# A change to a kernel

A Trainium2 kernel in raw Bass. Each change is traced through the code before it is run; then its result is given, and at the end why.

## The inputs

From the reference program:

~~~python
kernel_name = 'mk_xattn_ffn_d1_seqx_r4_2b3bef'
~~~

The reference program's inputs, by name, type and shape:

~~~text
x: float32 [8, 512, 512]
ctx_2048: float32 [8, 1601, 512]
L0_xattn_wq: float32 [512, 512]
L0_xattn_bq: float32 [512]
L0_xattn_wkv: float32 [1024, 512]
L0_xattn_bkv: float32 [1024]
L0_xattn_wp: float32 [512, 512]
L0_xattn_bp: float32 [512]
L0_ffn_w_gate: float32 [512, 8]
L0_ffn_wi_0: float32 [8, 512, 256]
L0_ffn_wi_1: float32 [8, 512, 256]
L0_ffn_wo: float32 [8, 256, 512]
~~~

## The kernel

This version passes the check below. Parts that the changes do not touch are left out, as marked.

~~~python
import itertools
from contextlib import ExitStack, contextmanager
import concourse.bass as bass
from concourse import mybir
F32 = mybir.dt.float32
F16 = mybir.dt.float16
BF16 = mybir.dt.bfloat16
I32 = mybir.dt.int32
U32 = mybir.dt.uint32
ALU = mybir.AluOpType
ACT = mybir.ActivationFunctionType
AX = mybir.AxisListType
P = 128
B, N, C = 8, 512, 512
M = 1601
H, DH = 16, 32
E, TOPK, FF = 8, 2, 256
# ... lines 18 to 24 left out
WSCALE = 64.0
# ... lines 26 to 29 left out
def phase(nc):
    with ExitStack() as held:
        sems = []
        def sem(name):
            sems.append(held.enter_context(nc.semaphore(name)))
            return sems[-1]
        with nc.Block() as block:
            yield block, sem
        for s in sems:
            nc.gpsimd.sem_clear(s)
        nc.all_engine_barrier()
class Steps:
    def __init__(self, eng, sem):
        self.eng, self.sem, self.n = eng, sem, 0
# ... lines 44 to 47 left out
def sbuf(nc, held, name, shape, dt):
    return held.enter_context(nc.sbuf_tensor(name, shape, dt))
def banks(nc, held, names, dt=F32):
    n = 512 if dt == F32 else 1024
    return [held.enter_context(nc.psum_tensor(x, [P, n], dt)) for x in names]
# ... lines 53 to 62 left out
        def _(pool):
            pool.memset(k["ones"][:, :], 1.0).then_inc(filled, 1)
            pool.wait_ge(filled, 1)
            pool.affine_select(out=k["id32"][:, :], in_=k["ones"][:, :], compare_op=ALU.is_equal, fill=0.0,
                               base=0, pattern=[[-1, P]], channel_multiplier=1).then_inc(cut, 1)
        @block.vector
        def _(dve):
            dve.wait_ge(cut, 1)
            dve.tensor_copy(k["id16"][:, :], k["id32"][:, :])
            dve.tensor_copy(k["idb"][:, :], k["id32"][:, :])
    return k
def quantize_weight(nc, k, tag, w, w_t, s_row=None, s_col=None):
    with ExitStack() as held, phase(nc) as (block, sem):
# ... lines 76 to 84 left out
        loaded, step, quantized, spread, turned, rowed = (
            sem(x) for x in ("w_loaded", "w_step", "w_quantized", "w_spread", "w_turned", "w_rowed"))
        @block.sync
        def _(sp):
            sp.dma_start(w_n[:, :, :], w.rearrange("(t p) c -> p t c", p=P)).then_inc(loaded, 16)
# ... lines 90 to 113 left out
        def _(pe):
            pe.wait_ge(spread, 1)
            for t in range(CC):
                last = pe.matmul(ps_s[:, t * P:(t + 1) * P], k["ones"][:, :], diag[:, t, :], start=True, stop=True)
            last.then_inc(rowed, 1)
            pe.wait_ge(quantized, 1)
            for half in range(2):
                for c in range(2 * half, 2 * half + 2):
                    for t in range(CC):
                        at = (c % 2) * C + t * P
                        last = pe.transpose(ps_t[half][:, at:at + P], w_q[:, t, c * P:(c + 1) * P], k["idb"][:, :])
                last.then_inc(turned, 1)
def split_kv_weight(nc, wkv_t, wkv):
    with ExitStack() as held, phase(nc) as (block, sem):
        raw = sbuf(nc, held, "kv_raw", [P, CC, 2 * C], F32)
        loaded, high = sem("kv_loaded"), sem("kv_high")
        @block.sync
        def _(sp):
            for c in range(CC):
                sp.dma_start(raw[:, c, :], wkv_t[c * P:(c + 1) * P, :]).then_inc(loaded, 16)
        @block.vector
        def _(dve):
            dve.wait_ge(loaded, 16 * CC)
            for c in range(CC):
                dve.tensor_scalar(wkv[:, 0, c, :], raw[:, c, :], WSCALE, None, ALU.mult).then_inc(high, 1)
            for c in range(CC):
                dve.wait_ge(high, c + 1)
                dve.scalar_tensor_tensor(out=wkv[:, 1, c, :], in0=raw[:, c, :], scalar=WSCALE,
                                         in1=wkv[:, 0, c, :], op0=ALU.mult, op1=ALU.subtract)
# ... lines 143 to 145 left out
    done(dve.scalar_tensor_tensor(out=tmp, in0=var, scalar=EPS, in1=tmp, op0=ALU.add, op1=ALU.mult))
    done(dve.tensor_scalar(tmp, tmp, -0.5, 1.5, ALU.mult, ALU.add))
    done(dve.tensor_tensor(rstd, rstd, tmp, ALU.mult))
ROUNDS = 4
# ... lines 150 to 165 left out
TT = B * N // P
TILES = 72
# ... lines 168 to 173 left out
    kind, _, r = job
# ... lines 175 to 193 left out
        self.table = {}
# ... lines 195 to 288 left out
def attention_pass(nc, k, t):
    plan = Plan()
    with phase(nc) as (block, sem):
# ... lines 292 to 305 left out
        xn_out = [sem(f"a_xn_out{n}") for n in range(2)]
# ... lines 307 to 320 left out
        def context_low(eng, b, n):
# ... lines 322 to 325 left out
            eng.tensor_tensor(t["ctx"][:, 1, c, a:e], t["ctx_raw"][p % NRAW][:, 0:e - a], t["ctx"][:, 0, c, a:e],
                              ALU.subtract).then_inc(ctx_split, 1)
        @block.sync
        def _(sp):
# ... lines 330 to 353 left out
            for s in range(FIRST, END):
                for b, _ in plan.at("q_load", s):
# ... lines 356 to 358 left out
                    sp.dma_start(t["xm"][:, :, :],
                                 t["x"][b * N:(b + 1) * N, :].rearrange("(t p) c -> p t c", p=P)).then_inc(q_in, 16)
# ... lines 361 to 371 left out
                for b, _ in plan.at("sx_load", s):
# ... lines 373 to 375 left out
                    sp.dma_start(t["sx_row"][:, :],
                                 t["sx"][b * N:(b + 1) * N][None, :].to_broadcast([P, N])).then_inc(sx_in, 16)
                for b, kb in plan.at("q_store", s):
# ... lines 379 to 382 left out
                    sp.dma_start(t["q_full"][kb, :, b * N:(b + 1) * N], t["xm"][:, kb, :]).then_inc(q_out[i % 2], 16)
# ... lines 384 to 388 left out
                for b, m in plan.at("x2_store", s):
                    sp.wait_ge(x2_ready, b * QT + m + 1)
                    sp.dma_start(token_rows(t["x2"], b, m), t["o_full"][b % 2][:, m, :]).then_inc(x2_out[m], 16)
                for b, m in plan.at("xn_store", s):
# ... lines 393 to 399 stand in the diff
        def _(pe):
            def do_scores(s):
                v, j, g = s // SLOTS, s % SLOTS // GROUPS, s % GROUPS
# ... lines 403 to 540 left out
        def _(act):
            def exponentials(s):
# ... lines 543 to 548 left out
                act.activation(t["p"][s % NP][0:r, 0:len(tiles) * N], t["ps_s"][s % 2][0:r, 0:len(tiles) * N],
                               ACT.Exp, scale=float(DH) ** -0.5 / WSCALE).then_inc(shifted, 1)
# ... lines 551 to 573 left out
            def context_high(b, n):
# ... lines 575 to 580 left out
                act.copy(t["ctx"][:, 0, c, a:e], t["ctx_raw"][p % NRAW][:, 0:e - a]).then_inc(ctx_high, 1)
            for s in range(FIRST, END):
# ... lines 583 to 603 left out
                for b, m in plan.at("q_turned", s):
# ... lines 605 to 608 left out
                    act.copy(t["xq_t"][:, :, m * P:(m + 1) * P],
                             bank(job)[:, :].bitcast(BF16)[:, 0:C].rearrange("p (c n) -> p c n", c=CC)).then_inc(freed(job), 1)
# ... lines 611 to 624 left out
                for b, m in plan.at("turned", s):
# ... lines 626 to 630 left out
                    act.copy(t["oq_t"][:, :, :],
                             bank(job)[:, :].bitcast(BF16)[:, 0:C].rearrange("p (c n) -> p c n", c=CC)).then_inc(freed(job), 1)
# ... lines 633 to 637 left out
                for b, m in plan.at("high", s):
                    i = b * QT + m
                    act.wait_ge(centred, i + 1)
                    if i >= 2:
                        act.wait_ge(xn_out[i % 2], 16 * (i // 2))
# ... lines 643 to 645 left out
                for b, m in plan.at("xn_copy", s):
# ... lines 647 to 649 left out
                    if i >= 2:
                        wait_matmuls(act, ("gate", (i - 2) // QT, (i - 2) % QT))
                    act.copy(t["xn_t"][i % 2][:, :, :, :].rearrange("p s c n -> p (s c n)"),
                             bank(job)[:, :].bitcast(F16)).then_inc(freed(job), 1)
        @block.vector
        def _(dve):
            done = Steps(dve, dve_step)
            def low_probabilities(s):
# ... lines 658 to 662 left out
                high = full.bitcast(BF16).rearrange("p (n two) -> p n two", two=2)[:, :, 1]
# ... lines 664 to 775 left out
                    dve.scalar_tensor_tensor(out=t["xn_parts"][i % 2][:, 1, :], in0=t["o_full"][b % 2][:, m, :],
                                             scalar=t["rstd"][:, m:m + 1], in1=t["xn_parts"][i % 2][:, 0, :],
                                             op0=ALU.mult, op1=ALU.subtract).then_inc(xn_low, 1)
# ... lines 779 to 847 left out
        sb = lambda name, shape, dt=F32: sbuf(nc, held, "a_" + name, shape, dt)
# ... lines 849 to 861 left out
        t["xn_parts"] = [sb(f"xn_parts{n}", [P, 2, C], F16) for n in range(2)]
# ... lines 863 to 874 left out
def judge_range(nc, k, t):
    with ExitStack() as held, phase(nc) as (block, sem):
        sb = lambda name, shape: sbuf(nc, held, "j_" + name, shape, F32)
# ... lines 878 to 898 left out
        def _(pe):
            pe.wait_ge(ready, 1)
            pe.matmul(ps[0:1, 0:1], fit[:, :], k["ones"][:, 0:1], start=True, stop=True).then_inc(summed, 1)
def attention_with_maximum(nc, k, t):
    ROUNDS = [range(0, 8), range(8, KT)]
    with ExitStack() as held:
        sb = lambda name, shape: sbuf(nc, held, "g_" + name, shape, F32)
# ... lines 906 to 920 left out
        with nc.Fori(0, B) as b, nc.Fori(0, NBLK) as kb, phase(nc) as (block, sem):
# ... lines 922 to 929 left out
            def _(sp):
                sp.dma_start(ctx[:, :, :], t["ctx_t"][bass.ds(b, 1), :, :].rearrange("a (c p) n -> p (a c) n", p=P)).then_inc(loaded, 16)
                for n in range(2):
                    sp.dma_start(w[:, n, :, :], t["wkv_t"][:, bass.ds(kb * P + n * C, P)].rearrange("(c p) f -> p c f", p=P)).then_inc(loaded, 16)
                with nc.allow_non_contiguous_dma(reason="one bias for each partition"):
                    sp.dma_start(bk[:, :], t["bkv"][bass.ds(kb * P, P)].rearrange("(p a) -> p a", a=1)).then_inc(loaded, 16)
                sp.dma_start(bv[:, :], t["bkv"][bass.ds(kb * P + C, P)][None, :].to_broadcast([P, P])).then_inc(loaded, 16)
                with nc.allow_non_contiguous_dma(reason="one bias for each partition"):
                    sp.dma_start(bq[:, :], t["bq_in"][bass.ds(kb * P, P)].rearrange("(p a) -> p a", a=1)).then_inc(loaded, 16)
                sp.dma_start(q_t[:, :], t["q_full"][bass.ds(kb, 1), :, bass.ds(b * N, N)].rearrange("a p n -> (a p) n")).then_inc(loaded, 16)
                sp.wait_ge(biased, 1)
                sp.dma_start(t["o"][bass.ds(b * N, N), bass.ds(kb * P, P)].rearrange("(t p) c -> p t c", p=P), out[:, :, :]).then_inc(stored, 16)
                sp.wait_ge(stored, 16)
# ... lines 943 to 985 left out
            def _(act):
                for i in range(len(STEPS)):
                    act.wait_ge(topped, i + 1)
                    if i > 0:
                        act.wait_ge(turned, 2 * i)
                        act.wait_ge(normed, i)
                    act.activation(prob[:, :], ps_s[:, 0:M], ACT.Exp, bias=top[:, 0:1], scale=scale,
                                   accum_out=total[:, 0:1]).then_inc(raised, 1)
# ... lines 994 to 1031 left out
def project_outputs(nc, k, t):
    with ExitStack() as held:
        sb = lambda name, shape, dt=F32: sbuf(nc, held, "u_" + name, shape, dt)
        o, xin, x2 = ([sb(f"{x}{n}", [P, QT, C]) for n in range(2)] for x in ("o", "xin", "x2"))
        oy, y, xn = sb("oy", [P, QT, C]), sb("y", [P, QT, C]), sb("xn", [P, QT, C])
        oq = [sb(f"oq{n}", [P, QT, C], BF16) for n in range(2)]
        oqt = sb("oqt", [P, CC, N], BF16)
        parts = [sb(f"parts{n}", [P, QT, 2, C], F16) for n in range(2)]
# ... lines 1040 to 1048 left out
        with nc.Fori(0, B // ROUNDS) as i, phase(nc) as (block, sem):
# ... lines 1050 to 1054 left out
            o_in, x_in, x2_out, xn_out = (
                [sem(f"u_{x}{n}") for n in range(2)] for x in ("o_in", "x_in", "x2_out", "xn_out"))
            @block.sync
            def _(sp):
                rows = lambda a, n: a[bass.ds(i * (ROUNDS * N) + n * N, N), :].rearrange("(t p) c -> p t c", p=P)
                def load(n):
# ... lines 1061 to 1063 left out
                    sp.dma_start(o[n % 2][:, :, :], rows(t["o"], n)).then_inc(o_in[n % 2], 16)
                    sp.dma_start(xin[n % 2][:, :, :], rows(t["x"], n)).then_inc(x_in[n % 2], 16)
                load(0)
                load(1)
                for n in range(ROUNDS):
                    sp.wait_ge(x2_ready, QT * (n + 1))
                    sp.dma_start(rows(t["x2"], n), x2[n % 2][:, :, :]).then_inc(x2_out[n % 2], 16)
                    if n + 2 < ROUNDS:
# ... lines 1072 to 1078 stand in the diff
            @block.gpsimd
            def _(pool):
                def add_bias(n):
                    pool.wait_ge(x_in[n % 2], 16 * (n // 2 + 1))
                    pool.tensor_tensor(xin[n % 2][:, :, :], xin[n % 2][:, :, :],
                                       t["bp_row"][:, None, :].to_broadcast([P, QT, C]), ALU.add).then_inc(biased, 1)
                add_bias(0)
                for n in range(ROUNDS):
# ... lines 1087 to 1096 left out
                    pool.wait_ge(high, n + 1)
                    pool.tensor_tensor(parts[n % 2][:, :, 1, :], xn[:, :, :], parts[n % 2][:, :, 0, :],
                                       ALU.subtract).then_inc(split, 1)
            @block.scalar
            def _(act):
# ... lines 1102 to 1107 left out
                for n in range(ROUNDS):
# ... lines 1109 to 1113 left out
                    if n >= 1:
                        act.wait_ge(split, n)
# ... lines 1116 to 1120 left out
                    if n >= 2:
                        act.wait_ge(xn_out[n % 2], 16 * (n // 2))
                    act.copy(parts[n % 2][:, :, 0, :], xn[:, :, :]).then_inc(high, 1)
                    for g in range(4):
                        act.wait_ge(xn_turned, 4 * n + g + 1)
                        if n >= 1 and g == 0:
                            act.wait_ge(gated, n)
# ... lines 1128 to 1130 left out
            def _(dve):
                done = Steps(dve, step)
                def quantize(n):
# ... lines 1134 to 1143 left out
                    dve.tensor_scalar(oq[n % 2][:, :, :], o[n % 2][:, :, :], ROUND, None, ALU.subtract).then_inc(quantized, 1)
                def read_logits(n):
                    dve.wait_ge(gated, n + 1)
# ... lines 1147 to 1177 left out
            def _(pe):
# ... lines 1179 to 1198 left out
                for n in range(ROUNDS):
                    if n + 1 < ROUNDS:
                        project(n + 1)
                    for g in range(4):
                        if g == 0:
                            pe.wait_ge(high, n + 1)
                        if g == 2:
                            pe.wait_ge(split, n + 1)
# ... lines 1207 to 1217 left out
                    for m in range(QT):
                        for part in range(2):
                            for c in range(CC):
                                last = pe.matmul(ps_g[:, m * 2 * E:(m + 1) * 2 * E],
                                                 parts_t[:, part, c, m * P:(m + 1) * P], t["gate"][:, c, :],
# ... lines 1223 to 1228 stand in the diff
        raw = [sbuf(nc, held, f"e_raw{n}", [P, 2, 2 * FF], F32) for n in range(PIECES)]
        loaded = [sem(f"e_loaded{n}") for n in range(PIECES)]
        high, split = sem("e_high"), sem("e_split")
        def weight_piece(e, n, part):
            return t["wi"][:, e, part, 2 * n:2 * n + 2, :] if n < 2 else t["wo"][:, e, part, :, :]
        sb = lambda name, shape, dt=F32: sbuf(nc, held, "r_" + name, shape, dt)
        best = sb("best", [P, TT, 8])
        index = sb("index", [P, TT, 8], U32)
        chosen = sb("chosen", [P, TOPK, TT])
# ... lines 1238 to 1242 left out
        gap, ratio, first = (sb(n, [P, TT]) for n in ("gap", "ratio", "first"))
        pos, where_f, where, within_f, within = (
            sb("pos", [P, TOPK, TT]), sb("where_f", [P, TOPK, TT]), sb("where", [P, TOPK, TT], F16),
            sb("within_f", [P, TOPK, TT]), sb("within", [P, TOPK, TT], F16))
        w_high = sb("w_high", [P, TOPK, TT], F16)
        w_low = sb("w_low", [P, TOPK, TT], F16)
# ... lines 1249 to 1260 stand in the diff
        tile_i = sb("tile_i", [1, TILES], I32)
        tile_f = sb("tile_f", [1, TILES])
        passed = sb("passed", [1, TILES, E])
        of_tile = sb("of_tile", [1, TILES])
        before = sb("before", [P, P])
        before_b = sb("before_b", [P, P], BF16)
        ones_b = sb("ones_b", [P, P], BF16)
        ps_before, ps_total, ps_table = banks(nc, held, ["r_pb", "r_pt", "r_ps"])
        made, spread, step, hot_ready, summed, gap_ready, ratio_ready, tile_ready, listed = (
            sem("r_" + n) for n in ("made", "spread", "step", "hot_ready", "summed", "gap_ready", "ratio_ready",
                                    "tile_ready", "listed"))
        marked = [sem(f"r_marked{c}") for c in range(TOPK)]
        @block.gpsimd
        def _(pool):
            pool.iota(experts_i[:, :], [[1, E]], base=0, channel_multiplier=0)
            pool.iota(tile_i[:, :], [[1, TILES]], base=0, channel_multiplier=0)
            pool.iota(lane_i[:, :, :], [[1, P]], base=0, channel_multiplier=0)
            pool.iota(number_i[:, :, :], [[1, TILES]], base=0, channel_multiplier=0)
            pool.iota(block_i[:, :], [[1, TT]], base=0, channel_multiplier=0)
            pool.iota(row_i[:, :], [[1, 1]], base=1, channel_multiplier=1)
            pool.affine_select(out=before[:, :], in_=k["ones"][:, :], compare_op=ALU.is_gt, fill=0.0, base=0,
                               pattern=[[1, P]], channel_multiplier=-1).then_inc(made, 1)
        @block.sync
        def _(sp):
            for e in range(E):
                for n in range(PIECES):
                    if e >= 1:
                        sp.wait_ge(split, PIECES * (e - 1) + n + 1)
                    for h in range(2):
                        if n < 2:
                            sp.dma_start(raw[n][:, :, h * FF:(h + 1) * FF],
                                         (t["wi_0"], t["wi_1"])[h][e, n * 2 * P:(n + 1) * 2 * P, :]
                                         .rearrange("(c p) f -> p c f", p=P)).then_inc(loaded[n], 16)
                        else:
                            sp.dma_start(raw[n][:, h, :], t["w_out"][e, h * P:(h + 1) * P, :]).then_inc(loaded[n], 16)
        @block.scalar
        def _(act):
            def high_pieces(experts):
                for e in experts:
                    for n in range(PIECES):
# ... lines 1301 to 1314 stand in the diff
        def _(pe):
            pe.wait_ge(hot_ready, 1)
            flat = any_hot_b[:, :, :].rearrange("p t e -> p (t e)")
            pe.matmul(ps_before[:, 0:TT * E], before_b[:, :], flat, start=True, stop=True)
            pe.matmul(ps_total[:, 0:TT * E], ones_b[:, :], flat, start=True, stop=True).then_inc(summed, 1)
# ... lines 1320 to 1326 stand in the diff
        @block.vector
        def _(dve):
            done = Steps(dve, step)
            pieces = iter([(e, n) for e in range(E) for n in range(PIECES)])
            def low_pieces(count):
                flat = lambda a: a.rearrange("p a b -> p (a b)")
                for e, n in itertools.islice(pieces, count):
                    dve.wait_ge(high, PIECES * e + n + 1)
                    dve.scalar_tensor_tensor(out=flat(weight_piece(e, n, 1)), in0=flat(raw[n][:, :, :]),
                                             scalar=WSCALE, in1=flat(weight_piece(e, n, 0)), op0=ALU.mult,
                                             op1=ALU.subtract).then_inc(split, 1)
# ... lines 1338 to 1343 left out
            dve.tensor_tensor(gap[:, :], best[:, :, 1], best[:, :, 0], ALU.subtract).then_inc(gap_ready, 1)
# ... lines 1345 to 1379 left out
            done(dve.tensor_tensor(starts[:, :], e_src[:, :], tiles[:, :], ALU.subtract))
            done(dve.tensor_scalar(base[:, :], starts[:, :], float(P), None, ALU.mult))
            done(dve.tensor_tensor(place[:, :, :], src[:, :, :], total[:, :, :], ALU.subtract))
            done(dve.tensor_tensor(place[:, :, :], place[:, :, :], base[:, None, :].to_broadcast([P, TT, E]), ALU.add))
            done(dve.tensor_tensor(flat(place), flat(place), ps_before[:, 0:TT * E], ALU.add))
            low_pieces(2)
            for c in range(TOPK):
# ... lines 1387 to 1393 stand in the diff
            dve.tensor_copy(where[:, :, :], where_f[:, :, :])
            done(dve.scalar_tensor_tensor(out=within_f[:, :, :], in0=where_f[:, :, :], scalar=float(-P), in1=pos[:, :, :],
                                          op0=ALU.mult, op1=ALU.add))
            dve.tensor_copy(within[:, :, :], within_f[:, :, :])
            dve.wait_ge(ratio_ready, 1)
            done(dve.tensor_scalar(first[:, :], ratio[:, :], 1.0, None, ALU.add))
            done(dve.reciprocal(first[:, :], first[:, :]))
            dve.tensor_copy(t["weights"][:, 0, :], first[:, :])
            done(dve.tensor_tensor(t["weights"][:, 1, :], ratio[:, :], first[:, :], ALU.mult))
# ... lines 1403 to 1420 stand in the diff
            done(dve.tensor_reduce(of_tile[:, :], passed[:, :, :], AX.X, ALU.add))
            done(dve.tensor_scalar(of_tile[:, :], of_tile[:, :], -1.0, None, ALU.add))
# ... lines 1423 to 1429 stand in the diff
                                          op0=ALU.mult, op1=ALU.add))
# ... lines 1431 to 1456 stand in the diff
        @block.gpsimd
# ... lines 1458 to 1474 stand in the diff
                sp.wait_ge(y_out[n], 16 * (TILES // NY))
        @block.tensor
        def _(pe):
            def turn_x(n):
# ... lines 1479 to 1486 stand in the diff
                pe.wait_ge(x_copied, n + 1)
                if n >= 2:
                    pe.wait_ge(multiplied, n - 1)
                for m in range(TERMS * CC):
                    c, term = m // TERMS, m % TERMS
                    x_part, w_part = (0, 1, 0)[term], (0, 0, 1)[term]
                    last = pe.matmul(ps_h[n % 2][:, :], xt[n % 2][:, x_part, c, :],
                                     t["wi"][:, bass.ds(e, 1), w_part, c, :].rearrange("p a f -> p (a f)"),
                                     start=(m == 0), stop=(m == TERMS * CC - 1))
                last.then_inc(hidden, 1)
            def turn_inner(n):
                pe.wait_ge(split, n + 1)
# ... lines 1499 to 1506 left out
            def produce(n, e):
                pe.wait_ge(i_copied, n + 1)
                if n >= 2:
                    pe.wait_ge(y_ready, n - 1)
# ... lines 1511 to 1519 left out
            for n in range(TILES + 2):
# ... lines 1521 to 1525 left out
                if n + 1 < TILES:
# ... lines 1527 to 1529 left out
        @block.scalar
        def _(act):
            def finish(n):
# ... lines 1533 to 1538 stand in the diff
                act.wait_ge(hidden, n + 1)
                act.activation(gate[n % 2][:, :], ps_h[n % 2][:, 0:FF], ACT.Silu, scale=1.0 / WSCALE).then_inc(gated, 1)
                act.wait_ge(multiplied, n + 1)
                act.copy(parts[n % 2][:, 0, :], inner[n % 2][:, :]).then_inc(high, 1)
                if n >= 2:
                    finish(n - 2)
            finish(TILES - 2)
            finish(TILES - 1)
        @block.vector
        def _(dve):
            def copy_x(n):
                dve.wait_ge(x_turned, n + 1)
                if n >= 2:
                    dve.wait_ge(hidden, n - 1)
                dve.tensor_copy(xt[n % 2][:, :, :, :].rearrange("p s c n -> p (s c n)"), ps_x[n % 2][:, :]).then_inc(x_copied, 1)
            def copy_inner(n):
                dve.wait_ge(i_turned, n + 1)
                if n >= 2:
# ... lines 1557 to 1612 stand in the diff
    t = {"x": x, "out": out, "ctx_t": ctx_t, "wkv_t": wkv_t, "bkv": bkv, "bq_in": bq, "wi_0": wi_0, "wi_1": wi_1,
         "w_out": w_out}
    for name, shape, dt in (
        ("q_full", (NBLK, P, B * N), F32),
# ... lines 1617 to 1634 stand in the diff
            t["wp_t"] = sbuf(nc, outputs, "wp_t", [P, CC, C], BF16)
            t["o_inv"] = sbuf(nc, outputs, "o_inv", [P, UNITS, HB, QT], F32)
            t["moments"] = sbuf(nc, outputs, "moments", [P, TT, 2], F32)
            with ExitStack() as early:
                t["wkv"] = sbuf(nc, early, "wkv", [P, 2, CC, 2 * C], F16)
                t["wq_t"] = sbuf(nc, early, "wq_t", [P, CC, C], BF16)
                t["bk"], t["bv_row"] = sbuf(nc, early, "bk", [P, NBLK], F32), sbuf(nc, early, "bv_row", [P, C], F32)
                t["sq"], t["bq"] = (sbuf(nc, early, n, [P, NBLK], F32) for n in ("sq", "bq"))
                with ExitStack() as first, phase(nc) as (block, sem):
                    gate_raw = sbuf(nc, first, "gate_raw", [P, CC, E], F32)
                    rows_in, high = sem("rows_in"), sem("gate_high")
                    @block.sync
                    def _(sp):
                        sp.dma_start(t["bp_row"][:, :], bp[None, :].to_broadcast([P, C])).then_inc(rows_in, 16)
                        sp.dma_start(t["bv_row"][:, :], bkv[C:2 * C][None, :].to_broadcast([P, C])).then_inc(rows_in, 16)
                        sp.dma_start(gate_raw[:, :, :], w_gate.rearrange("(c p) e -> p c e", p=P)).then_inc(rows_in, 16)
                        with nc.allow_non_contiguous_dma(reason="one bias for each partition"):
                            sp.dma_start(t["bk"][:, :], bkv[0:C].rearrange("(k p) -> p k", p=P)).then_inc(rows_in, 16)
                            sp.dma_start(t["bq"][:, :], bq.rearrange("(k p) -> p k", p=P)).then_inc(rows_in, 16)
                        sp.wait_ge(rows_in, 80)
                    @block.vector
                    def _(dve):
                        dve.memset(k["eps"][:, :], EPS)
                        dve.wait_ge(rows_in, 80)
                        dve.tensor_scalar(t["bk"][:, :], t["bk"][:, :], WSCALE, None, ALU.mult)
                        dve.tensor_scalar(t["gate"][:, :, 0:E], gate_raw[:, :, :], WSCALE, None, ALU.mult).then_inc(high, 1)
                        dve.wait_ge(high, 1)
                        dve.scalar_tensor_tensor(out=t["gate"][:, :, E:2 * E], in0=gate_raw[:, :, :], scalar=WSCALE,
                                                 in1=t["gate"][:, :, 0:E], op0=ALU.mult, op1=ALU.subtract)
# ... lines 1664 to 1667 left out
            judge_range(nc, k, t)
            unfit = nc.values_load(t["unfit"][0:1, 0:1], min_val=0, max_val=1)
            with nc.If(unfit > 0):
                attention_with_maximum(nc, k, t)
# ... lines 1672 to 1684 stand in the diff
    from concourse import mybir as _mybir
    from concourse.bass_utils import run_bass_kernel_spmd as _run
    nc = _bacc.Bacc("TRN2", target_bir_lowering=False, num_devices=1)
    order = [("x", (0, 1, 2)), ("ctx_2048", (0, 2, 1)), ("L0_xattn_wq", (0, 1)), ("L0_xattn_bq", (0,)),
# ... lines 1689 to 1700 left out
~~~

## The check

Each version is built for the chip and then run in the instruction-level simulator with its race detector on. The run must end, and the outputs must be finite and agree with the reference within bounds. A version can fail by a data race, a semaphore race, a deadlock, NaN or inf, wrong values, a read of memory that it has not written, or a refusal by the build. The simulator fills memory that was never written with NaN and refuses most reads of bytes that still belong to an earlier tile.

## Change 1, to the kernel above

~~~diff
--- before.py
+++ after.py
@@ -393,7 +393,7 @@
                     i = b * QT + m
                     sp.wait_ge(xn_low, i + 1)
                     sp.dma_start(token_rows(t["xn"], b, m),
-                                 t["xn_parts"][i % 2][:, :, :].rearrange("p s c -> p (s c)")).then_inc(xn_out[i % 2], 16)
+                                 t["xn_parts"][i % 2][:, :, :].rearrange("p s c -> p (s c)").bitcast(F32)).then_inc(xn_out[i % 2], 16)
             for n in range(2):
                 sp.wait_ge(xn_out[n], 16 * B * QT // 2)
         @block.tensor
@@ -1072,7 +1072,7 @@
                         load(n + 2)
                     sp.wait_ge(split, n + 1)
                     sp.dma_start(rows(t["xn"], n),
-                                 parts[n % 2][:, :, :, :].rearrange("p t s c -> p t (s c)")).then_inc(xn_out[n % 2], 16)
+                                 parts[n % 2][:, :, :, :].rearrange("p t s c -> p t (s c)").bitcast(F32)).then_inc(xn_out[n % 2], 16)
                 for n in range(2):
                     sp.wait_ge(x2_out[n], 16 * ROUNDS // 2)
                     sp.wait_ge(xn_out[n], 16 * ROUNDS // 2)
@@ -1223,6 +1223,8 @@
                                                  start=(part == 0 and c == 0), stop=(part == 1 and c == CC - 1))
                     last.then_inc(gated, 1)
 PIECES = 3
+VALUES = 6
+NOWHERE = 1 << 20
 MB = FF // P
 def route(nc, k, t):
     with ExitStack() as held, phase(nc) as (block, sem):
@@ -1249,12 +1251,17 @@
         block_i, block_f = sb("block_i", [P, TT], I32), sb("block_f", [P, TT], F16)
         row_i, row_1 = sb("row_i", [P, 1], I32), sb("row_1", [P, 1])
         spare = sb("spare", [P, 1])
-        lane_i, lane = sb("lane_i", [P, P, 1], I32), sb("lane", [P, P, TT], F16)
-        number_i, number = sb("number_i", [P, TILES, 1], I32), sb("number", [P, TILES, TT], F16)
+        lane_i, number_i = sb("lane_i", [P, P, 1], I32), sb("number_i", [P, TILES, 1], I32)
         lane_hot = [sb(f"lane_hot{c}", [P, P, TT], F16) for c in range(TOPK)]
-        tile_hot = [sb(f"tile_hot{c}", [P, TILES, TT], F16) for c in range(TOPK)]
-        marks = [sb(f"marks{c}", [P, 4, TILES, TT], F16) for c in range(TOPK)]
-        table = sb("table", [P, 4, TILES])
+        marks = [sb(f"marks{c}", [P, VALUES, TILES, TT], F16) for c in range(TOPK)]
+        tile_hot = [marks[c][:, VALUES - 1, :, :] for c in range(TOPK)]
+        number = marks[1][:, 2, :, :]
+        lane = marks[1][:, 0:2, :, :].rearrange("p v q n -> p (v q n)")[:, 0:P * TT].rearrange("p (l n) -> p l n", n=TT)
+        second, tile_1, other_tile, other_lane = (
+            sb("second", [P, TOPK, TT]), sb("tile_1", [P, TOPK, TT]), sb("other_tile", [P, TOPK, TT], F16),
+            sb("other_lane", [P, TOPK, TT], F16))
+        partner = sb("partner", [P, TILES])
+        table = sb("table", [P, VALUES, TILES])
         empty, token = sb("empty", [P, TILES]), sb("token", [P, TILES])
         experts_i = sb("experts_i", [P, E], I32)
         experts = sb("experts", [P, E])
@@ -1301,14 +1308,14 @@
                         act.wait_ge(loaded[n], 32 * (e + 1))
                         act.mul(weight_piece(e, n, 0), raw[n][:, :, :], WSCALE).then_inc(high, 1)
             act.wait_ge(made, 1)
-            act.copy(lane[:, :, :], lane_i[:, :, :].to_broadcast([P, P, TT]))
-            act.copy(number[:, :, :], number_i[:, :, :].to_broadcast([P, TILES, TT])).then_inc(spread, 1)
+            act.copy(lane, lane_i[:, :, :].to_broadcast([P, P, TT]))
+            act.copy(number, number_i[:, :, :].to_broadcast([P, TILES, TT])).then_inc(spread, 1)
             act.wait_ge(gap_ready, 1)
             act.activation(ratio[:, :], gap[:, :], ACT.Exp, scale=1.0 / WSCALE).then_inc(ratio_ready, 1)
             high_pieces(range(0, 4))
             for c in range(TOPK):
-                act.wait_ge(tile_ready, c + 1)
-                act.activation(marks[c][:, 0, :, :], tile_hot[c][:, :, :], ACT.Identity,
+                act.wait_ge(tile_ready, TOPK)
+                act.activation(marks[c][:, 0, :, :], tile_hot[c], ACT.Identity,
                                scale=row_1[:, 0:1]).then_inc(marked[c], 1)
                 high_pieces(range(4 + 2 * c, 6 + 2 * c))
         @block.tensor
@@ -1320,7 +1327,7 @@
             for c in range(TOPK):
                 pe.wait_ge(marked[c], 2)
                 for n in range(TT):
-                    last = pe.matmul(ps_table[:, 0:4 * TILES], lane_hot[c][:, :, n],
+                    last = pe.matmul(ps_table[:, 0:VALUES * TILES], lane_hot[c][:, :, n],
                                      marks[c][:, :, :, n].rearrange("p v q -> p (v q)"),
                                      start=(c == 0 and n == 0), stop=(c == TOPK - 1 and n == TT - 1))
             last.then_inc(listed, 1)
@@ -1387,7 +1394,6 @@
                 last = dve.tensor_tensor(hot[:, c, :, :], hot[:, c, :, :], place[:, :, :], ALU.mult)
             done(last)
             done(dve.tensor_reduce(pos[:, :, :], hot[:, :, :, :], AX.X, ALU.add))
-            dve.tensor_copy(t["rows"][:, :, :], pos[:, :, :])
             done(dve.tensor_scalar(where_f[:, :, :], pos[:, :, :], 1.0 / P, -0.5 + 0.5 / P, ALU.mult, ALU.add))
             done(dve.tensor_scalar(where_f[:, :, :], where_f[:, :, :], ROUND, None, ALU.add))
             done(dve.tensor_scalar(where_f[:, :, :], where_f[:, :, :], ROUND, None, ALU.subtract))
@@ -1403,18 +1409,31 @@
             done(dve.tensor_copy(w_high[:, :, :], t["weights"][:, :, :]))
             done(dve.tensor_tensor(w_low[:, :, :], t["weights"][:, :, :], w_high[:, :, :], ALU.subtract))
             low_pieces(2)
+            done(dve.tensor_tensor(second[:, 1, :], pos[:, 1, :], pos[:, 0, :], ALU.is_gt))
+            dve.tensor_scalar(second[:, 0, :], second[:, 1, :], -1.0, 1.0, ALU.mult, ALU.add)
+            done(dve.tensor_scalar(tile_1[:, :, :], where_f[:, :, :], 1.0, None, ALU.add))
+            for c in range(TOPK):
+                dve.tensor_tensor(other_tile[:, c, :], tile_1[:, 1 - c, :], second[:, c, :], ALU.mult)
+                last = dve.tensor_tensor(other_lane[:, c, :], within_f[:, 1 - c, :], second[:, c, :], ALU.mult)
+            done(last)
             dve.wait_ge(spread, 1)
             for c in range(TOPK):
+                dve.tensor_tensor(lane_hot[c][:, :, :], lane, within[:, c, None, :].to_broadcast([P, P, TT]), ALU.is_equal)
+            for c in range(TOPK):
+                dve.tensor_tensor(tile_hot[c], number, where[:, c, None, :].to_broadcast([P, TILES, TT]),
+                                  ALU.is_equal).then_inc(tile_ready, 1)
+            dve.wait_ge(tile_ready, TOPK)
+            low_pieces(1)
+            for c in range(TOPK):
                 over = lambda a: a[:, c, None, :].to_broadcast([P, TILES, TT])
-                dve.tensor_tensor(tile_hot[c][:, :, :], number[:, :, :], over(where), ALU.is_equal).then_inc(tile_ready, 1)
-                dve.wait_ge(tile_ready, c + 1)
-                dve.tensor_tensor(lane_hot[c][:, :, :], lane[:, :, :],
-                                  within[:, c, None, :].to_broadcast([P, P, TT]), ALU.is_equal)
-                dve.tensor_tensor(marks[c][:, 1, :, :], tile_hot[c][:, :, :],
+                dve.tensor_tensor(marks[c][:, 1, :, :], tile_hot[c],
                                   block_f[:, None, :].to_broadcast([P, TILES, TT]), ALU.mult)
+                dve.tensor_tensor(marks[c][:, 2, :, :], tile_hot[c], over(w_high), ALU.mult)
                 low_pieces(2)
-                dve.tensor_tensor(marks[c][:, 2, :, :], tile_hot[c][:, :, :], over(w_high), ALU.mult)
-                dve.tensor_tensor(marks[c][:, 3, :, :], tile_hot[c][:, :, :], over(w_low), ALU.mult).then_inc(marked[c], 1)
+                dve.tensor_tensor(marks[c][:, 3, :, :], tile_hot[c], over(w_low), ALU.mult)
+                dve.tensor_tensor(marks[c][:, 4, :, :], tile_hot[c], over(other_tile), ALU.mult)
+                dve.wait_ge(marked[c], 1)
+                dve.tensor_tensor(tile_hot[c], tile_hot[c], over(other_lane), ALU.mult).then_inc(marked[c], 1)
                 low_pieces(2)
             done(dve.tensor_tensor(passed[:, :, :], tile_f[:, :, None].to_broadcast([1, TILES, E]),
                                    starts[0:1, None, :].to_broadcast([1, TILES, E]), ALU.is_ge))
@@ -1423,7 +1442,7 @@
             dve.tensor_copy(t["expert_of"][:, :], of_tile[:, :])
             low_pieces(3)
             dve.wait_ge(listed, 1)
-            done(dve.tensor_copy(table[:, :, :].rearrange("p v q -> p (v q)"), ps_table[:, 0:4 * TILES]))
+            done(dve.tensor_copy(table[:, :, :].rearrange("p v q -> p (v q)"), ps_table[:, 0:VALUES * TILES]))
             dve.tensor_tensor(t["slot_weight"][:, :], table[:, 2, :], table[:, 3, :], ALU.add)
             dve.tensor_scalar(empty[:, :], table[:, 0, :], 0.0, None, ALU.is_equal)
             done(dve.scalar_tensor_tensor(out=token[:, :], in0=table[:, 1, :], scalar=float(P), in1=table[:, 0, :],
@@ -1431,26 +1450,43 @@
             done(dve.tensor_scalar(empty[:, :], empty[:, :], spare[:, 0:1], None, ALU.mult))
             done(dve.tensor_tensor(token[:, :], token[:, :], empty[:, :], ALU.add))
             dve.tensor_scalar(t["slots"][:, :], token[:, :], -1.0, None, ALU.add)
+            done(dve.tensor_scalar(empty[:, :], table[:, 4, :], 0.5, float(NOWHERE), ALU.is_lt, ALU.mult))
+            done(dve.scalar_tensor_tensor(out=partner[:, :], in0=table[:, 4, :], scalar=float(P), in1=table[:, 5, :],
+                                          op0=ALU.mult, op1=ALU.add))
+            done(dve.scalar_tensor_tensor(out=partner[:, :], in0=partner[:, :], scalar=float(-P), in1=empty[:, :],
+                                          op0=ALU.add, op1=ALU.max))
+            dve.tensor_copy(t["partners"][:, :], partner[:, :])
+            dve.scalar_tensor_tensor(out=t["targets"][:, :], in0=token[:, :], scalar=-1.0, in1=empty[:, :],
+                                     op0=ALU.add, op1=ALU.max)
             done(dve.tensor_scalar(t["slot_weight"][:, :], t["slot_weight"][:, :], 1.0 / WSCALE, None, ALU.mult))
             low_pieces(E * PIECES)
-NX = 4
+NX = 6
 NY = 4
+NZ = 5
+NR = 3
+BEHIND = 6
+ADDED = 4
 def run_experts(nc, k, t):
     with ExitStack() as held, phase(nc) as (block, sem):
         sb = lambda name, shape, dt: sbuf(nc, held, "f_" + name, shape, dt)
-        xs = [sb(f"xs{n}", [P, 2 * C], F16) for n in range(NX)]
+        xs = [sb(f"xs{n}", [P, 2 * C], F32) for n in range(NX)]
         xt = [sb(f"xt{n}", [P, 2, CC, P], F16) for n in range(2)]
         gate = [sb(f"gate{n}", [P, FF], F32) for n in range(2)]
         inner = [sb(f"inner{n}", [P, FF], F32) for n in range(2)]
         parts = [sb(f"parts{n}", [P, 2, FF], F16) for n in range(2)]
         it = [sb(f"it{n}", [P, 2, MB, P], F16) for n in range(2)]
         y = [sb(f"y{n}", [P, C], F32) for n in range(NY)]
+        z = [sb(f"z{n}", [P, C], F32) for n in range(NZ)]
+        other = [sb(f"other{n}", [P, C], F32) for n in range(NR)]
         ps_x = banks(nc, held, ["f_px0", "f_px1"], F16)
         ps_h = banks(nc, held, ["f_ph0", "f_ph1"])
         ps_i = banks(nc, held, ["f_pi0", "f_pi1"], F16)
         ps_y = banks(nc, held, ["f_py0", "f_py1"])
         x_in = [sem(f"f_x_in{n}") for n in range(NX)]
         y_out = [sem(f"f_y_out{n}") for n in range(NY)]
+        z_out = [sem(f"f_z_out{n}") for n in range(NZ)]
+        other_in = [sem(f"f_other_in{n}") for n in range(NR)]
+        cleared, begun, added = sem("f_cleared"), sem("f_begun"), sem("f_added")
         x_turned, x_copied, hidden, gated, multiplied, high, split, i_turned, i_copied, produced, y_ready = (
             sem("f_" + n) for n in ("x_turned", "x_copied", "hidden", "gated", "multiplied", "high", "split",
                                     "i_turned", "i_copied", "produced", "y_ready"))
@@ -1458,17 +1494,38 @@
         def _(pool):
             def gather(n):
                 if n >= NX:
-                    pool.wait_ge(x_turned, n - NX + 1)
+                    pool.wait_ge(begun, n - NX + 1)
                 pool.indirect_dma_start(
-                    out=xs[n % NX][:, :], out_offset=None, in_=t["xn"][:, :],
+                    out=xs[n % NX][:, :], out_offset=None, in_=t["xr"][:, :],
                     in_offset=bass.IndirectOffsetOnAxis(ap=t["slots"][:, n:n + 1], axis=0)).then_inc(x_in[n % NX], 16)
-            for n in range(TILES):
-                gather(n)
+            def gather_other(n):
+                if n == 1:
+                    pool.wait_ge(cleared, 1)
+                if n >= NR:
+                    pool.wait_ge(added, n - NR + 1)
+                pool.wait_ge(y_out[(n - 1) % NY], 16 * ((n - 1) // NY + 1))
+                pool.indirect_dma_start(
+                    out=other[n % NR][:, :], out_offset=None, in_=t["ys"][0:n * P, :],
+                    in_offset=bass.IndirectOffsetOnAxis(ap=t["partners"][:, n:n + 1], axis=0),
+                    bounds_check=n * P - 1, oob_is_err=False).then_inc(other_in[n % NR], 16)
+            def scatter(n):
+                pool.wait_ge(added, n + 1)
+                pool.indirect_dma_start(
+                    out=t["out"][:, :], out_offset=bass.IndirectOffsetOnAxis(ap=t["targets"][:, n:n + 1], axis=0),
+                    in_=z[n % NZ][:, :], in_offset=None,
+                    bounds_check=B * N - 1, oob_is_err=False).then_inc(z_out[n % NZ], 16)
+            for n in range(TILES + BEHIND + 3):
+                if n < TILES:
+                    gather(n)
+                if BEHIND < n < TILES + BEHIND:
+                    gather_other(n - BEHIND)
+                if n >= BEHIND + 3:
+                    scatter(n - BEHIND - 3)
+            for n in range(NZ):
+                pool.wait_ge(z_out[n], 16 * len(range(n, TILES, NZ)))
         @block.sync
         def _(sp):
             for n in range(TILES):
-                if n % 2 == 1 and n // 2 < TT:
-                    sp.dma_start(t["res"][:, n // 2, :], t["x2"][n // 2 * P:(n // 2 + 1) * P, :]).then_inc(t["res_in"], 16)
                 sp.wait_ge(y_ready, n + 1)
                 sp.dma_start(t["ys"][n * P:(n + 1) * P, :], y[n % NY][:, :]).then_inc(y_out[n % NY], 16)
             for n in range(NY):
@@ -1479,8 +1536,9 @@
                 pe.wait_ge(x_in[n % NX], 16 * (n // NX + 1))
                 if n >= 2:
                     pe.wait_ge(x_copied, n - 1)
+                parts_x = xs[n % NX][:, 0:C].bitcast(F16)
                 for b in range(2 * CC):
-                    last = pe.transpose(ps_x[n % 2][:, b * P:(b + 1) * P], xs[n % NX][:, b * P:(b + 1) * P],
+                    last = pe.transpose(ps_x[n % 2][:, b * P:(b + 1) * P], parts_x[:, b * P:(b + 1) * P],
                                         k["id16"][:, :])
                 last.then_inc(x_turned, 1)
             def hide(n, e):
@@ -1533,6 +1591,7 @@
                 act.wait_ge(produced, n + 1)
                 if n >= NY:
                     act.wait_ge(y_out[n % NY], 16 * (n // NY))
+                    act.wait_ge(begun, n - NY + 1)
                 act.activation(y[n % NY][:, :], ps_y[n % 2][:, :], ACT.Copy,
                                scale=t["slot_weight"][:, n:n + 1]).then_inc(y_ready, 1)
             for n in range(TILES):
@@ -1557,56 +1616,38 @@
                     dve.wait_ge(produced, n - 1)
                 dve.tensor_copy(it[n % 2][:, :, :, :].rearrange("p s m n -> p (s m n)"),
                                 ps_i[n % 2][:, 0:2 * MB * P]).then_inc(i_copied, 1)
+            def begin_sum(n):
+                dve.wait_ge(y_ready, n + 1)
+                if n >= NZ:
+                    dve.wait_ge(z_out[n % NZ], 16 * (n // NZ))
+                dve.tensor_tensor(z[n % NZ][:, :], y[n % NY][:, :], xs[n % NX][:, C:2 * C],
+                                  ALU.add).then_inc(begun, 1)
+            def add_other(n):
+                dve.wait_ge(begun, n + 1)
+                if n >= 1:
+                    dve.wait_ge(other_in[n % NR], 16 * ((n - 1) // NR + 1))
+                dve.tensor_tensor(z[n % NZ][:, :], z[n % NZ][:, :], other[n % NR][:, :], ALU.add).then_inc(added, 1)
+            for n in range(NR):
+                last = dve.memset(other[n][:, :], 0.0)
+            last.then_inc(cleared, 1)
             copy_x(0)
-            for n in range(TILES):
-                if n >= 1:
+            for n in range(TILES + ADDED):
+                if 1 <= n <= TILES:
                     copy_inner(n - 1)
                 if n + 1 < TILES:
                     copy_x(n + 1)
-                dve.wait_ge(gated, n + 1)
-                dve.scalar_tensor_tensor(out=inner[n % 2][:, :], in0=ps_h[n % 2][:, FF:2 * FF],
-                                         scalar=1.0 / WSCALE, in1=gate[n % 2][:, :], op0=ALU.mult,
-                                         op1=ALU.mult).then_inc(multiplied, 1)
-                dve.wait_ge(high, n + 1)
-                dve.tensor_tensor(parts[n % 2][:, 1, :], inner[n % 2][:, :], parts[n % 2][:, 0, :],
-                                  ALU.subtract).then_inc(split, 1)
-            copy_inner(TILES - 1)
-def combine(nc, t):
-    with ExitStack() as held, phase(nc) as (block, sem):
-        NB = 4
-        rows = [sbuf(nc, held, f"c_rows{n}", [P, TOPK, C], F32) for n in range(NB)]
-        res = t["res"]
-        y_in = [sem(f"c_y_in{n}") for n in range(NB)]
-        out = sem("c_out")
-        first, second = sem("c_first"), sem("c_second")
-        @block.gpsimd
-        def _(pool):
-            for n in range(TT):
-                if n >= NB:
-                    pool.wait_ge(second, n - NB + 1)
-                for c in range(TOPK):
-                    pool.indirect_dma_start(
-                        out=rows[n % NB][:, c, :], out_offset=None, in_=t["ys"][:, :],
-                        in_offset=bass.IndirectOffsetOnAxis(ap=t["rows"][:, c, n:n + 1], axis=0)).then_inc(y_in[n % NB], 16)
-        @block.vector
-        def _(dve):
-            for n in range(TT):
-                if n == 0:
-                    dve.wait_ge(t["res_in"], 16 * TT)
-                dve.wait_ge(y_in[n % NB], 16 * TOPK * (n // NB + 1))
-                dve.scalar_tensor_tensor(out=res[:, n, :], in0=rows[n % NB][:, 0, :],
-                                         scalar=1.0, in1=res[:, n, :],
-                                         op0=ALU.mult, op1=ALU.add).then_inc(first, 1)
-                dve.wait_ge(first, n + 1)
-                dve.scalar_tensor_tensor(out=res[:, n, :], in0=rows[n % NB][:, 1, :],
-                                         scalar=1.0, in1=res[:, n, :],
-                                         op0=ALU.mult, op1=ALU.add).then_inc(second, 1)
-        @block.scalar
-        def _(act):
-            for n in range(TT):
-                act.wait_ge(second, n + 1)
-                act.dma_start(t["out"][n * P:(n + 1) * P, :], res[:, n, :]).then_inc(out, 16)
-            act.wait_ge(out, 16 * TT)
+                if n < TILES:
+                    dve.wait_ge(gated, n + 1)
+                    dve.scalar_tensor_tensor(out=inner[n % 2][:, :], in0=ps_h[n % 2][:, FF:2 * FF],
+                                             scalar=1.0 / WSCALE, in1=gate[n % 2][:, :], op0=ALU.mult,
+                                             op1=ALU.mult).then_inc(multiplied, 1)
+                    dve.wait_ge(high, n + 1)
+                    dve.tensor_tensor(parts[n % 2][:, 1, :], inner[n % 2][:, :], parts[n % 2][:, 0, :],
+                                      ALU.subtract).then_inc(split, 1)
+                if 2 <= n < TILES + 2:
+                    begin_sum(n - 2)
+                if n >= ADDED:
+                    add_other(n - ADDED)
 def program(nc, x, ctx_t, wq, bq, wkv_t, bkv, wp, bp, w_gate, wi_0, wi_1, w_out, out):
     x = x.rearrange("b n c -> (b n) c")
     out = out.rearrange("b n c -> (b n) c")
@@ -1617,18 +1658,18 @@
         ("q_t", (2, NBLK, P, B * N), F16),
         ("sx", (B * N,), F32),
         ("o", (B * N, C), F32),
-        ("x2", (B * N, C), F32),
-        ("xn", (B * N, 2 * C), F16),
+        ("xr", (B * N, 2 * C), F32),
         ("ys", (TILES * P, C), F32),
     ):
         t[name] = nc.dram_tensor("d_" + name, shape, dt).ap()
+    t["xn"], t["x2"] = t["xr"][:, 0:C], t["xr"][:, C:2 * C]
     with ExitStack() as held:
         sb = lambda name, shape, dt=F32: sbuf(nc, held, name, shape, dt)
         k = make_constants(nc, held)
         k["eps"] = sb("eps", [P, 1])
         t["unfit"] = sb("unfit", [1, 1], I32)
         t["gate"], t["logits"] = sb("gate", [P, CC, 2 * E], F16), sb("logits", [P, TT, E])
-        t["rows"], t["weights"] = sb("rows", [P, TOPK, TT], U32), sb("weights", [P, TOPK, TT])
+        t["weights"] = sb("weights", [P, TOPK, TT])
         t["expert_of"] = sb("expert_of", [1, TILES], I32)
         with ExitStack() as outputs:
             t["bp_row"], t["sp_row"] = (sbuf(nc, outputs, n, [P, C], F32) for n in ("bp_row", "sp_row"))
@@ -1672,13 +1713,10 @@
                 project_outputs(nc, k, t)
         t["wi"] = sb("wi_parts", [P, E, 2, CC, 2 * FF], F16)
         t["wo"] = sb("wo_parts", [P, E, 2, MB, C], F16)
-        t["slots"] = sb("slots", [P, TILES], U32)
+        t["slots"], t["partners"], t["targets"] = (sb(n, [P, TILES], U32) for n in ("slots", "partners", "targets"))
         t["slot_weight"] = sb("slot_weight", [P, TILES])
         route(nc, k, t)
-        t["res"] = sb("res", [P, TT, C])
-        t["res_in"] = held.enter_context(nc.semaphore("res_in"))
         run_experts(nc, k, t)
-        combine(nc, t)
 def kernel(**inputs):
     import numpy as _np
     import concourse.bacc as _bacc
~~~

### Trace

1. Hunks in order.
   - The two xn stores gain `.bitcast(F32)`.
   - `VALUES = 6` and `NOWHERE` appear.
   - route: `tile_hot`, `number` and `lane` become views of `marks`; `second`, `tile_1`, `other_tile`, `other_lane` and `partner` are new; `table` grows.
   - Activation writes the views and waits `tile_ready` for TOPK.
   - The table matmul widens to 432 columns.
   - `t["rows"]` goes.
   - Marks are reordered, with a Vector wait on `marked[c]`.
   - `partners` and `targets` are computed.
   - run_experts: `xs` is F32 with 6 slots; `z` (5) and `other` (3) are new; semaphores `z_out`, `other_in`, `cleared`, `begun`, `added`; scatter to `out`.
   - `combine`, `res` and `res_in` go.
   - DRAM `xr` holds xn and x2 side by side.

2. DRAM layout. An xn row was 2C = 1024 F16 = 2048 bytes; bitcast gives 512 F32, equal to `t["xr"][:, 0:C]`. x2 takes columns 512 to 1023. The column ranges are disjoint, so stores to the two halves do not meet. `xs[n % NX][:, 0:C].bitcast(F16)` is again 1024 F16, and eight blocks of 128 cover it. Both halves of every row are stored before the phase ends. The body of `token_rows` is left out.

3. Does aliasing destroy `lane` or `number` early? `lane` needs 128*32 = 4096 elements; `marks[1][:, 0:2]` has 2*72*32 = 4608. `number` is value 2 and `tile_hot[1]` is value 5, so all are disjoint. The Vector engine issues both lane comparisons, then both tile comparisons, each incrementing `tile_ready`. Activation waits for 2 before writing `marks[c][:, 0]`, and Vector waits `tile_ready, TOPK` before writing values 1 and 2. The Trainium skill's TensorE page calls this queue strict FIFO, and both lane reads precede the increments. The overwrite is closed by `act.wait_ge(tile_ready, TOPK)` on Activation and `dve.wait_ge(tile_ready, TOPK)` on Vector.

4. In-place value 5. Activation reads `tile_hot[c]` and increments `marked[c]`; Vector waits 1, overwrites, and increments to 2; PE waits 2. Only Activation can supply the first increment, so the wait is not ambiguous. Values 1 to 4 precede value 5 on Vector.

5. Does the new wait on `marked[c]` close a cycle with the weight pieces? Activation runs `high_pieces(range(0, 4))` before marking c=0. Piece (3,2) is loaded after `split` >= 3*2+2+1 = 9. Vector's printed low pieces before that wait are 2+2+1+2 = 7. For c=1, Activation also needs (5,2), so `split` >= 15; printed low pieces total 7+2+2 = 11. The omitted Vector lines (1338-1343, 1345-1379) must therefore supply at least 4. They may contain further `low_pieces` calls; those deciding lines are left out. The inserted `low_pieces(1)` does not by itself settle the count. This remains an open risk, not a shown failure.

6. Upper side: low pieces before `tile_ready` must not exceed the 12 highs available. The printed ones there are 4 (before the tile comparisons), so 8 omitted are allowed.

7. Table values. 6*72 = 432 FP32 = 1728 bytes, inside one 2 KiB bank. Each slot has at most one contributor. `other_tile` is at most 72 and `other_lane` at most 127, exact in F16. `second[:, 1]` is pos1 > pos0, and `second[:, 0]` is its complement. Partner is (where+1)*128 + lane - 128, the other slot's position. A first slot or an empty slot has value 4 equal to 0, giving NOWHERE = 1048576 for both partner and target. `empty` is rewritten only after the `done` on the token sum.

8. Is the partner always earlier than the tile? The two choices are different experts, and tiles belong to one expert. The lower position is thus in a lower tile, under n*128. The gather of `ys[0:n*P]` waits `y_out` for tile n-1. The loop has already waited for tiles 0 to n-2, so all rows have landed. The sync store of tile n writes rows from n*P upward.

9. Slots of `other`. n=1 waits `other_in[1]` for 16, n=3 waits `other_in[0]` for 16*(2//3+1) = 16, n=4 waits `other_in[1]` for 32, n=71 waits `other_in[2]` for 16*(70//3+1) = 384. Slot 2 receives 2,5,...,71, which is 24 transfers = 384. Tile 0 adds memset zeros. Skipped lanes keep zeros or old finite rows. `cleared` sits on the last memset, in FIFO order, and the pool waits for it at n=1. Reuse waits `added` n-2, the add of tile n-3.

10. Slots of `xs` and `y`. gather(6) waits `begun` 1: tile 0's sum has read the residual, and it waited `y_ready`, which follows the transposes. finish(4) waits `y_out[0]` 16 and `begun` 1, so both readers of `y[0]` are done. The sum's read of `xs` is ordered behind `x_in` through PE, `x_copied`, `hidden` and `y_ready`.

11. Slots of `z`. begin_sum(5) waits `z_out[0]` 16, from scatter(0). The final waits use `len(range(n, TILES, NZ))`: 15 for slots 0 and 1, 14 for the rest, sum 72. add_other waits `begun` n+1 before its in-place sum.

12. Does run_experts block? Vector trip n does begin_sum(n-2) and add_other(n-4). Pool trip m does gather(m), needing begin_sum(m-6); gather_other(m-6), needing add_other(m-9); then scatter(m-9). Middle case, Vector trip 22: begin_sum(20) needs scatter(15), pool trip 24. That trip's gather(24) needs begin_sum(18), gather_other(18) needs add_other(15), and scatter(15) needs add_other(15), all from earlier Vector trips. add_other(18), also trip 22, needs gather_other(18), again pool trip 24. On Pool, copy_x(23) needs gather(23). Ends: begin_sum(71) at trip 73, add_other(71) at 75, gather_other(71) at pool trip 77, scatter(71) at 80, the last trip. No cycle appears, given the omitted PE loop keeps its order.

13. Scatter. Several scatters may be in flight without mutual waits. The DMA page of the Trainium skill says same-queue DMAs are unordered and that indices within one must be unique. Each token has exactly one second slot, so real rows are disjoint, across scatters too, and together they cover all 4096. How the detector bounds a data-dependent write is not printed. Result: y + x2 + partner's y, equal to the old combine.

14. Space. In route the old lane, number, tile_hot and marks took 8192+4608+9216+36864 = 58880 bytes; the new marks take 55296. Additions are about 2 KiB. In run_experts, removing `res` frees 65536 against growth near 32 KiB. Both fit where the old one did.

15. Removed names: `rows`, `res`, `res_in` and `combine` have no printed reader left; `x2` and `xn` are reassigned as slices before use.

16. Weighing. The printed lines give correct values and ordered slots. Residual risks: the low-piece count of step 5, needing four omitted pieces, then the detector's view of concurrent scatters. The riskiest new access is the gather from `ys`, closed by `pool.wait_ge(y_out[(n - 1) % NY], 16 * ((n - 1) // NY + 1))` with its earlier trips. The forecast is a pass.

Verdict before the run: it passes the check (chance of passing: 76 in 100).

### Result

The version passed the check. It also gave the right result on a Trainium2 chip.

## Why change 1 passed

A near version failed with a data race:

~~~text
RaceCondition: Single-core race (core 0)
READ(f_z0) without proper synchronization with prior op WRITE(f_z0) which is DVE instruction #2365, but this READ is only synchronized with DVE instructions through #2364.
[cut]
~~~

From that version to this one:

~~~diff
--- before.py
+++ after.py
@@ -1621,8 +1621,8 @@
                 if n >= NZ:
                     dve.wait_ge(z_out[n % NZ], 16 * (n // NZ))
-                dve.scalar_tensor_tensor(out=z[n % NZ][:, :], in0=y[n % NY][:, :], scalar=t["slot_weight"][:, n:n + 1],
-                                         in1=xs[n % NX][:, C:2 * C], op0=ALU.mult,
-                                         op1=ALU.add).then_inc(begun, 1)
+                dve.tensor_tensor(z[n % NZ][:, :], y[n % NY][:, :], xs[n % NX][:, C:2 * C],
+                                  ALU.add).then_inc(begun, 1)
             def add_other(n):
+                dve.wait_ge(begun, n + 1)
                 if n >= 1:
                     dve.wait_ge(other_in[n % NR], 16 * ((n - 1) // NR + 1))
~~~

The easiest break is the sum in `z`. `begin_sum` writes it, and two trips later `add_other` reads and rewrites it in place on the same engine. `dve.wait_ge(begun, n + 1)` in `add_other` orders that read behind the write. The near version lacked the wait, and its message names a READ of `f_z0` against DVE #2365, synchronized only through #2364.

The message does not name the tile; it is likely 70, since 70 % 5 = 0. `begin_sum(70)` follows `copy_inner(71)` in trip 72. `begin_sum(71)` waits `y_ready`, which proves `copy_inner(71)` done through `i_copied` and `produced`, but not the `begin_sum(70)` behind it. Up to trip 72 the `high` wait, fed by `multiplied`, gave that order.

The rule comes from the message and from the Trainium skill's VectorE page: same-engine program order does not make a read-after-write safe. That page also measured that one intervening DVE op removes the stale read; here other sums stand between, so the likely pair may be harmless on the chip (not run).

The near version also multiplied `y` by `slot_weight`, which `finish` as printed already applies through `scale=t["slot_weight"][:, n:n + 1]`. The new `tensor_tensor` removes that second weighting; its effect was not run.

The trace in hindsight. Step 11 decided it with "add_other waits `begun` n+1 before its in-place sum", though it closed the point without saying why a same-engine wait is needed, and step 16 ranked the `ys` gather as riskiest instead. Steps 5 and 6 rested on left-out lines: the printed low pieces are 7 and 11 against the needed 9 and 15, so at least four stand in omitted lines. The pass settles that the simulator finds no deadlock there, and that the detector accepts the concurrent scatters. Step 12 assumed the order of the omitted PE loop; the pass bears it out. The correct chip result is reported separately from the simulator pass.

To carry over. When a change splits a sum into a write and a later in-place update on VectorE, check that a wait or an explicit drain orders the update behind the write, such as a wait on the write's own semaphore, and trace the drain trips, where waits that ordered the pair indirectly are no longer issued.
